# A change to a kernel

A Trainium2 kernel in Tile for eight cores. Each change is traced through the code before it is run; then its result is given, and at the end why.

## The inputs

From the reference program:

~~~python
kernel_name = 'mk_seq_preln_d1_jaxref_r8_27af44'
~~~

The reference program's inputs, by name, type and shape, before any split over the cores:

~~~text
L0_attn_x: bfloat16 [8, 256, 128]
L0_attn_W_xproj: bfloat16 [96, 128]
L0_attn_W_dt: bfloat16 [128, 64]
L0_attn_b_dt: bfloat16 [128]
L0_attn_A_log: bfloat16 [128, 16]
L0_attn_D: bfloat16 [128]
L0_ffn_router_weight: bfloat16 [8, 128]
L0_ffn_ff_pre_act_weight: bfloat16 [8, 512, 128]
L0_ffn_gate_weight: bfloat16 [8, 512, 128]
L0_ffn_ff_post_act_weight: bfloat16 [8, 128, 512]
~~~

## The kernel

This version passes the check below.

~~~python
import math
from contextlib import ExitStack
import ml_dtypes
import numpy as np
import concourse.bass as bass
from concourse import mybir
from concourse.kernels.custom_comms.mesh import tile_mesh_allgather_device
BF = mybir.dt.bfloat16
F32 = mybir.dt.float32
U32 = mybir.dt.uint32
ACT = mybir.ActivationFunctionType
ALU = mybir.AluOpType
AX = mybir.AxisListType
E = mybir.EngineType
GROUPS = [list(range(8))]
CAP, EPS = 640, 1.1920929e-07
DIAG = (False, False)
BANKS = {"ra": 2, "rb": 2, "po": 2}
ORDER = """
selx3:V selx1:P bn_0:V selx0:P ag_0:V lnv_0:S selx2:P ~12 Tw:PE exv_0:S xn_0:V expA:S bn_1:V wdtTc:S ~2 Tx_0:PE
selA3:V selA0:P wc:PE xT_0:S wcc:S bdf:V wBC:V ag_1:V ~2 z_0:PE selA1:V selA2:P wT0:PE lnv_1:S za_0:S bc_0:PE exv_1:S
zm_0:V ze_0:S xn_1:V wT1:PE bcc_0:S mine0:V zl_0:S wT2:PE mine1:S Tx_1:PE dl_0:V snd0:P dgD:V xT_1:S pd01:PE dx_0:V
snd1:P mine2:S Tr:PE px01:PE px02:PE ex01:S snd2:P bt01:V pd02:PE cp02:S xi0:PE pd00:PE z_1:PE sc01:V ex02:S px03:PE
bt02:P px00:PE za_1:S pd03:PE cp00:S bt03:V hc01:P ze_1:S ex03:S bt00:V ~7 bc_1:PE zl_1:S sc02:V zm_1:S cy1:P bcc_1:S
~2 y01:PE dl_1:P ex00:S dx_1:P sc03:V rwT:S ~5 pd13:PE cy2:S hc02:P px13:PE ex13:S pd12:PE px12:PE sc00:V ex12:S
pd10:PE hc03:P y02:PE cp12:S pd11:PE cp13:S bt12:V cy3:P ~3 y03:PE cy0:S hc00:V ex11:S px10:PE bt13:P sc12:V px11:PE
cp10:S y00:PE cp11:S bs0:V ex10:S bt10:V ag0:V x2c0:S sc13:V tbl:S r00:P r10:P h20:V hc13:P bt11:V ~23 xi1:PE Th0:PE
sc10:V hT0:S ~3 p01:PE y13:PE p05:PE pc01:S sc11:V g03:PE hc10:P g00:PE pc05:S p04:PE lm0:PE si00:S p07:PE lg0:V
hc11:V pc04:S y10:PE mx0:V hc12:V ~1 y11:PE si03:S p06:PE dd0:V mi0:V y12:PE th0:S xf0:P pc07:S g07:PE tp0:V tm0:P
bs1:V ea0:P g01:PE tr0:V si07:S ag1:V eb0:P p00:PE te0:V x2c1:V r01:P zs0:V es0:V ua0:P si01:S m00:V ~1 g04:PE r11:P
pc06:S g02:PE da0:V ub0:V m01:P o00:PE db0:V si04:S h21:V p02:PE rc0:V Th1:PE si02:S kw0:V p03:PE m04:V g06:PE m07:P
hT1:S c00:V g05:PE m03:V si06:S lm1:PE o04:PE lg1:S si05:S m02:V g17:PE m06:P o03:PE si17:S c04:V g13:PE mx1:V p12:PE
c03:S mi1:V o02:PE dd1:V si13:S m05:P p14:PE c02:V a03:PE g12:PE th1:S pc14:S g16:PE tm1:V tr1:V o06:PE si12:S xf1:P
tp1:P o05:PE ea1:V te1:P c06:V si16:S es1:P g10:PE ua1:V m12:V o07:PE c05:S g14:PE si10:S zs1:V a05:PE eb1:V o01:PE
da1:V c07:S ub1:V p10:PE db1:V c01:S p16:PE rc1:V si14:S m10:V a07:PE kw1:P cn:PE a01:PE g15:PE pc16:S o12:PE cnc:V
fin0:V p13:PE csd:P m14:V si15:S send0:P o10:PE m16:P c12:V p15:PE pc13:S g11:PE c10:V o14:PE m15:V si11:S p11:PE
o16:PE m13:V c14:S p17:PE m11:V c16:S a14:PE o13:PE a16:PE o15:PE m17:V c13:S c15:S a13:PE o11:PE o17:PE c11:S a15:PE
c17:V a11:PE fin1:V cs:V send1:P cm:V cf:V
"""
def input_shard_spec():
    s = ("core_a", "core_b", "hbm")
    return {
        "L0_attn_x": (s, None, None),
        "L0_ffn_ff_pre_act_weight": (s, None, None),
        "L0_ffn_gate_weight": (s, None, None),
        "L0_ffn_ff_post_act_weight": (s, None, None),
    }
def kernel(tc, ins, outs):
    nc = tc.nc
    bf = lambda a: np.ascontiguousarray(np.asarray(a).astype(ml_dtypes.bfloat16))
    p = np.arange(128)
    sely_d = nc.inline_tensor(bf((p // 16)[:, None] == np.arange(8)[None, :]), "c_sely")
    toks_d = nc.inline_tensor(np.arange(2048, dtype=np.float32), "c_toks")
    x, out = ins["L0_attn_x"], outs[0]
    V, S, P, T = nc.vector, nc.scalar, nc.gpsimd, nc.tensor
    with ExitStack() as st:
        cst = st.enter_context(tc.sbuf_pool(name="cst", bufs=1))
        wk = st.enter_context(tc.sbuf_pool(name="wk", bufs=3))
        ps = st.enter_context(tc.psum_pool(name="ps", bufs=1))
        sb = lambda shape, dt, name: cst.tile(shape, dt, name=name)
        bank = lambda tag, shape=(128, 512), dt=F32, bufs=2: ps.tile(list(shape), dt, tag=tag, name=tag, bufs=bufs)
        S.preload_act_table_set("natural_log_exp_and_others")
        x_sb = sb([128, 2, 128], BF, "x_sb")
        ident = sb([128, 128], BF, "ident")
        sely = sb([128, 8], BF, "sely")
        sel = sb([128, 2048], BF, "sel")
        wx = sb([96, 128], BF, "wx")
        wdt = sb([128, 64], BF, "wdt")
        alog = sb([128, 16], BF, "alog")
        bdt = sb([128, 1], BF, "bdt")
        dcol = sb([128, 1], BF, "dcol")
        rw = sb([8, 128], BF, "rw")
        wraw = [sb([128, 4, 128], BF, f"wraw{q}") for q in range(3)]
        mine = [sb([128, 512], BF, f"mine{q}") for q in range(3)]
        wall = [sb([128, 8, 512], BF, f"wall{q}") for q in range(3)]
        outb = [sb([128, 128], BF, f"outb{j}") for j in range(2)]
        oall = [sb([32, 8, 4, 128], BF, f"oall{j}") for j in range(2)]
        SP = nc.sync
        xv = x[0].rearrange("(j p) d -> j p d", p=128)
        SP.dma_start(x_sb[:, 0, :], xv[0])
        S.dma_start(wdt[:], ins["L0_attn_W_dt"][:, :])
        SP.dma_start(wx[:], ins["L0_attn_W_xproj"][:, :])
        S.dma_start(x_sb[:, 1, :], xv[1])
        SP.dma_start(alog[:], ins["L0_attn_A_log"][:, :])
        S.dma_start(bdt[:], ins["L0_attn_b_dt"][:].rearrange("(p o) -> p o", o=1))
        w1, wg, w2 = (ins["L0_ffn_ff_pre_act_weight"], ins["L0_ffn_gate_weight"], ins["L0_ffn_ff_post_act_weight"])
        SP.dma_start(wraw[0][:], wg[0].rearrange("(c p) h -> p c h", p=128))
        SP.dma_start(wraw[1][:], w1[0].rearrange("(c p) h -> p c h", p=128))
        SP.dma_start(wraw[2][:].rearrange("p a b -> p (a b)"), w2[0])
        SP.dma_start(sely[:], sely_d[:, :])
        SP.dma_start(dcol[:], ins["L0_attn_D"][:].rearrange("(p o) -> p o", o=1))
        SP.dma_start(rw[:], ins["L0_ffn_router_weight"][:, :])
        mytok = sb([128, 2], F32, "mytok")
        SP.dma_start(mytok[:], toks_d[bass.ds(SP.partition_id() * 256, 256)].rearrange("(j p) -> p j", p=128))
        ones = sb([128, 1], BF, "ones")
        cnt = sb([1, 32], F32, "cnt")
        pick = sb([128, 2, 2, 8], BF, "pick")
        call = sb([1, 8, 32], F32, "call")
        csum = sb([1, 8], F32, "csum")
        cmax = sb([1, 1], F32, "cmax")
        over = sb([1, 1], mybir.dt.int32, "over")
        cs = st.enter_context(ExitStack())
        cc = cs.enter_context(tc.collective(replica_groups=GROUPS, shared_outs=[t[:] for t in wall + oall + [call]], sems=4))
        cs.enter_context(tc.manual_schedule(engines={E.DVE, E.Activation, E.Pool, E.PE, E.SP}))
        P.memset(ones[:], 1.0)
        junk = sb([128, 256], BF, "junk")
        V.memset(junk[:], 0.0)
        idf = sb([128, 128], F32, "idf")
        P.iota(idf[:], [[1, 128]], base=0, channel_multiplier=-1, allow_small_or_imprecise_dtypes=True)
        iot = sb([128, 8], F32, "iot")
        P.iota(iot[:], [[1, 8]], base=0, channel_multiplier=0, allow_small_or_imprecise_dtypes=True)
        epst = sb([128, 1], F32, "epst")
        V.memset(epst[:], 1e-5)
        mhalf = sb([128, 1], F32, "mhalf")
        V.memset(mhalf[:], -0.5)
        dA = [[sb([128, 4, 128 + 2 * j], F32, f"dA{j}_{u}") for u in range(4)] for j in range(2)]
        bt = [[sb([128, 4, 128 + 2 * j], BF, f"bt{j}_{u}") for u in range(4)] for j in range(2)]
        for u in range(4):
            V.memset(dA[0][u][:, :, 0:1], 0.0)
            V.memset(dA[1][u][:, :, 0:2], 0.0)
            V.memset(bt[1][u][:, :, 0:1], 0.0)
        V.tensor_scalar(ident[:], idf[:], 0.0, None, ALU.is_equal)
        xln = sb([128, 2, 128], BF, "xln")
        xlnT = sb([128, 256], BF, "xlnT")
        xs = [xlnT[:, 0:128], xlnT[:, 128:256]]
        rstd = [sb([128, 1], F32, f"rstd{j}") for j in range(2)]
        mv = [sb([128, 2], F32, f"mv{j}") for j in range(2)]
        wdtT = sb([64, 128], BF, "wdtT")
        wBC = sb([128, 2, 8, 16], BF, "wBC")
        wcomb = sb([128, 128], BF, "wcomb")
        expA = sb([128, 16], BF, "expA")
        bdf = sb([128, 1], F32, "bdf")
        selA = [sb([128, 32, 16], BF, f"selA{u}") for u in range(4)]
        delta = [sb([128, 128], BF, f"delta{j}") for j in range(2)]
        dx = [sb([128, 128], BF, f"dx{j}") for j in range(2)]
        bc8 = [sb([128, 2, 128], BF, f"bc8{j}") for j in range(2)]
        zc = [sb([128, 128], F32, f"zc{j}") for j in range(2)]
        zr = [sb([128, 128], F32, f"zr{j}") for j in range(2)]
        rwT = sb([128, 8], BF, "rwT")
        diagD = sb([128, 128], BF, "diagD")
        dxr = [[sb([128, 4, 128], BF, f"dxr{j}_{u}") for u in range(4)] for j in range(2)]
        py = [bank(f"py{j}", bufs=1) for j in range(2)]
        fl = lambda t: t[:].rearrange("p a b -> p (a b)")
        v4 = lambda t: t[:].rearrange("p (a b) -> p a b", a=4)
        hs = [[sb([128, 4, 128 + 2 * j], BF, f"h{j}_{u}") for u in range(4)] for j in range(2)]
        hcs = [[sb([128, 4, 128], BF, f"hc{j}_{u}") for u in range(4)] for j in range(2)]
        x2 = [sb([128, 128], F32, f"x2{j}") for j in range(2)]
        h2 = [sb([128, 128], BF, f"h2{j}") for j in range(2)]
        h2T = [sb([128, 128], BF, f"h2T{j}") for j in range(2)]
        kw8 = [sb([128, 8], F32, f"kw8{j}") for j in range(2)]
        acc = [sb([128, 128], F32, f"acc{j}") for j in range(2)]
        diag = [sb([128, 1024], BF, f"diag{j}") if DIAG[j] else None for j in range(2)]
        h2k = [sb([128, 1024], BF, f"h2k{j}") if DIAG[j] else None for j in range(2)]
        bcast = lambda j, k: bc8[j][:, k, :].unsqueeze(1).broadcast_to([128, 4, 128])
        small = (("b1", 6), ("bst", 6), ("mv", 2), ("rs", 1), ("lg", 8), ("m8", 8), ("ixf", 2), ("dl", 8), ("th", 8), ("ta", 8), ("tb", 8), ("ex", 8),
                 ("zs", 1), ("es", 1), ("den", 1), ("t1", 8))
        L = [{n: sb([128, k], F32, f"{n}{j}") for n, k in small} for j in range(2)]
        for j in range(2):
            L[j].update({f"eq{k}": pick[:, j, k, :] for k in range(2)})
        ix = [sb([128, 8], U32, f"ix{j}") for j in range(2)]
        eng = {"V": V, "S": S, "P": P}
        cpy = lambda e, o, i: S.copy(o, i) if e == "S" else eng[e].tensor_copy(o, i)
        pt = {}
        ops = {}
        op = lambda name, fn, alloc=None: ops.__setitem__(name, (fn, alloc))
        wide = ((128, 1024), BF)
        def t_small(b):
            T.transpose(b[:64, :128], wdt[:], ident[:])
            T.transpose(b[:, 128:224], wx[:], ident[:96, :96])
        op("Tw", t_small, ("ra", *wide))
        op("wdtTc", lambda e: cpy(e, wdtT[:], pt["Tw"][:64, :128]))
        op("wc", lambda b: T.matmul(b[:, :128], wx[0:64, :], wdtT[:], start=True, stop=True), ("po",))
        op("wcc", lambda e: cpy(e, wcomb[:], pt["wc"][:, :128]))
        op("wBC", lambda e: cpy(e, wBC[:], pt["Tw"][:, 192:224].rearrange("p (k n) -> p k n", k=2).unsqueeze(2).broadcast_to([128, 2, 8, 16])))
        op("expA", lambda e: S.activation(expA[:], alog[:], ACT.Exp))
        op("bdf", lambda e: cpy(e, bdf[:], bdt[:]))
        for u in range(4):
            op(f"selx{u}", lambda e, u=u: cpy(e, sel[:, u * 512 : (u + 1) * 512].rearrange("p (a b) -> p a b", b=16),
                                              ident[:, u * 32 : (u + 1) * 32].unsqueeze(2).broadcast_to([128, 32, 16])))
        op("dgD", lambda e: eng[e].tensor_tensor(diagD[:], ident[:], dcol[:].broadcast_to([128, 128]), ALU.mult))
        for u in range(4):
            op(f"selA{u}", lambda e, u=u: eng[e].tensor_tensor(
                selA[u][:], ident[:, u * 32 : (u + 1) * 32].unsqueeze(2).broadcast_to([128, 32, 16]),
                expA[:].unsqueeze(1).broadcast_to([128, 32, 16]), ALU.mult))
        def front(j):
            d = L[j]
            op(f"bn_{j}", lambda e: V.bn_stats(d["b1"][:], x_sb[:, j, :]))
            op(f"ag_{j}", lambda e: V.bn_aggr(mv[j][:], d["b1"][:]))
            op(f"lnv_{j}", lambda e: S.activation(rstd[j][:], mv[j][:, 1:2], ACT.Ln, bias=epst[:]))
            op(f"exv_{j}", lambda e: S.activation(rstd[j][:], rstd[j][:], ACT.Exp, scale=-0.5))
            op(f"xn_{j}", lambda e: V.tensor_scalar(xln[:, j, :], x_sb[:, j, :], mv[j][:, 0:1], rstd[j][:], ALU.subtract, ALU.mult))
            op(f"Tx_{j}", lambda b: T.transpose(b[:, :128], xln[:, j, :], ident[:]), ("rb", *wide))
            op(f"xT_{j}", lambda e: cpy(e, xs[j], pt[f"Tx_{j}"][:, :128]))
            op(f"z_{j}", lambda b: T.matmul(b[:, :128], wcomb[:], xs[j], start=True, stop=True), ("po",))
            op(f"za_{j}", lambda e: S.activation(zc[j][:], pt[f"z_{j}"][:, :128], ACT.Abs, bias=bdf[:]))
            op(f"zm_{j}", lambda e: S.activation(zr[j][:], pt[f"z_{j}"][:, :128], ACT.Relu, bias=bdf[:]) if e == "S" else
               V.tensor_scalar(zr[j][:], pt[f"z_{j}"][:, :128], bdf[:], 0.0, ALU.add, ALU.max))
            op(f"ze_{j}", lambda e: S.activation(zc[j][:], zc[j][:], ACT.Exp, scale=-1.0))
            op(f"zl_{j}", lambda e: S.activation(zc[j][:], zc[j][:], ACT.Ln, bias=1.0))
            op(f"dl_{j}", lambda e: eng[e].tensor_tensor(delta[j][:], zr[j][:], zc[j][:], ALU.add))
            op(f"dx_{j}", lambda e: eng[e].tensor_tensor(dx[j][:], delta[j][:], xs[j], ALU.mult))
            def bcmm(b):
                for k in range(2):
                    T.matmul(b[:, k * 128 : (k + 1) * 128], wBC[:, k].rearrange("p a b -> p (a b)"), xs[j], start=True, stop=True)
            op(f"bc_{j}", bcmm, ("rb",))
            op(f"bcc_{j}", lambda e: cpy(e, fl(bc8[j]), pt[f"bc_{j}"][:, :256]))
            def res():
                T.matmul(py[j][:, :128], ident[:], x_sb[:, j, :], start=True, stop=False)
                T.matmul(py[j][:, :128], xs[j], diagD[:], start=False, stop=False)
            op(f"xi{j}", res)
        for j in range(2):
            front(j)
        winc = [None] * 3
        def weights(q):
            def wtr(b):
                for c in range(4):
                    T.transpose(b[:, c * 128 : (c + 1) * 128], wraw[q][:, c, :], ident[:])
            op(f"wT{q}", wtr, ("rb" if q == 1 else "ra", *wide))
            op(f"mine{q}", lambda e: cpy(e, mine[q][:], pt[f"wT{q}"][:, :512]))
            def snd(e):
                winc[q] = cc.remote_dma_broadcast_einops(wall[q][:], mine[q][:], remote_sem=cc.sems[0], repeat="R p f -> S p R f")
                if q == 2:
                    cc.wait_inc(cc.sems[0], sum(winc), acquire=[w[:] for w in wall])
            op(f"snd{q}", snd)
        for q in range(3):
            weights(q)
        op("Tr", lambda b: T.transpose(b[:, :8], rw[:], ident[:8, :8]), ("po", *wide))
        op("rwT", lambda e: cpy(e, rwT[:], pt["Tr"][:, :8]))
        def unit(j, u):
            def pd(b):
                for k in range(4):
                    T.matmul(b[:, k * 128 : (k + 1) * 128], selA[u][:, k * 8 : (k + 1) * 8, :].rearrange("p a b -> p (a b)"), delta[j][:], start=True, stop=True)
            def pdx(b):
                for k in range(4):
                    i = 4 * u + k
                    T.matmul(b[:, k * 128 : (k + 1) * 128], sel[:, i * 128 : (i + 1) * 128], dx[j][:], start=True, stop=True)
            def ymm():
                last = not DIAG[j] and sum(f"y{j}{v}" in done for v in range(4)) == 3
                for k in range(4):
                    i = 4 * u + k
                    T.matmul(py[j][:, i * 8 : (i + 1) * 8], hcs[j][u][:, k, :], sely[:], start=False, stop=last and k == 3)
            op(f"pd{j}{u}", pd, ("ra",))
            op(f"px{j}{u}", pdx, ("rb",))
            op(f"ex{j}{u}", lambda e: S.activation(dA[j][u][:, :, 1 + j :], v4(pt[f"pd{j}{u}"])[:, :, 1 - j :], ACT.Exp, scale=-1.0))
            op(f"cp{j}{u}", lambda e: cpy(e, fl(dxr[j][u]), pt[f"px{j}{u}"][:]))
            op(f"bt{j}{u}", lambda e: eng[e].tensor_tensor(
                bt[j][u][:, :, 2 * j :], dxr[j][u][:] if f"cp{j}{u}" in done else v4(pt[f"px{j}{u}"]), bcast(j, 0), ALU.mult))
            op(f"sc{j}{u}", lambda e: V.tensor_tensor_scan(fl(hs[j][u]), fl(dA[j][u]), fl(bt[j][u]), 0.0, ALU.mult, ALU.add))
            if j == 0:
                op(f"cy{u}", lambda e: cpy(e, bt[1][u][:, :, 1:2], hs[0][u][:, :, 127:128]))
            op(f"hc{j}{u}", lambda e: eng[e].tensor_tensor(hcs[j][u][:], hs[j][u][:, :, 2 * j :], bcast(j, 1), ALU.mult))
            op(f"y{j}{u}", ymm)
        for j in range(2):
            for u in range(4):
                unit(j, u)
        def route(j):
            d = L[j]
            res = lambda: py[j][:, :128]
            op(f"bs{j}", lambda e: V.bn_stats(d["bst"][:], res()))
            op(f"ag{j}", lambda e: V.bn_aggr(d["mv"][:], d["bst"][:]))
            def r0(e):
                if e == "S":
                    S.activation(d["rs"][:], d["mv"][:, 1:2], ACT.Ln, bias=epst[:])
                else:
                    P.tensor_tensor(d["rs"][:], d["mv"][:, 1:2], epst[:], ALU.add)
            def r1(e):
                if e == "S":
                    S.activation(d["rs"][:], d["rs"][:], ACT.Exp, scale=-0.5)
                else:
                    P.tensor_tensor(d["rs"][:], d["rs"][:], mhalf[:], ALU.pow)
            op(f"r0{j}", r0)
            op(f"r1{j}", r1)
            op(f"x2c{j}", lambda e: cpy(e, x2[j][:], res()))
            op(f"h2{j}", lambda e: V.tensor_scalar(h2[j][:], res(), d["mv"][:, 0:1], d["rs"][:], ALU.subtract, ALU.mult))
            op(f"Th{j}", lambda b: T.transpose(b[:, :128], h2[j][:], ident[:]), ("po", *wide))
            op(f"hT{j}", lambda e: cpy(e, h2T[j][:], pt[f"Th{j}"][:, :128]))
            op(f"lm{j}", lambda b: T.matmul(b[:, :8], h2T[j][:], rwT[:], start=True, stop=True), ("po",))
            op(f"lg{j}", lambda e: cpy(e, d["lg"][:], pt[f"lm{j}"][:, :8]))
            op(f"mx{j}", lambda e: V.max(d["m8"][:], d["lg"][:]))
            op(f"mi{j}", lambda e: V.max_index(ix[j][:], d["m8"][:], d["lg"][:]))
            op(f"xf{j}", lambda e: cpy(e, d["ixf"][:], ix[j][:, 0:2]))
            op(f"ea{j}", lambda e: eng[e].tensor_scalar(d["eq0"], iot[:], d["ixf"][:, 0:1], None, ALU.is_equal))
            op(f"eb{j}", lambda e: eng[e].tensor_scalar(d["eq1"], iot[:], d["ixf"][:, 1:2], None, ALU.is_equal))
            op(f"dd{j}", lambda e: eng[e].tensor_scalar(d["dl"][:], d["m8"][:], d["m8"][:, 0:1], None, ALU.subtract))
            op(f"th{j}", lambda e: S.activation(d["th"][:], d["dl"][:], ACT.Tanh, scale=0.5))
            op(f"tp{j}", lambda e: eng[e].tensor_scalar(d["ta"][:], d["th"][:], 1.0, None, ALU.add))
            op(f"tm{j}", lambda e: eng[e].tensor_scalar(d["tb"][:], d["th"][:], -1.0, 1.0, ALU.mult, ALU.add))
            op(f"tr{j}", lambda e: V.reciprocal(d["tb"][:], d["tb"][:]))
            op(f"te{j}", lambda e: eng[e].tensor_tensor(d["ex"][:], d["ta"][:], d["tb"][:], ALU.mult))
            op(f"zs{j}", lambda e: V.reduce_sum(d["zs"][:], d["ex"][:], AX.X))
            op(f"es{j}", lambda e: eng[e].tensor_tensor(d["es"][:], d["ex"][:, 0:1], d["ex"][:, 1:2], ALU.add))
            op(f"da{j}", lambda e: V.scalar_tensor_tensor(d["den"][:], d["zs"][:], EPS, d["es"][:], ALU.mult, ALU.max))
            op(f"db{j}", lambda e: V.scalar_tensor_tensor(d["den"][:], d["den"][:], EPS, d["es"][:], ALU.mult, ALU.max))
            op(f"ua{j}", lambda e: eng[e].tensor_scalar(d["t1"][:], d["eq0"], d["ex"][:, 0:1], None, ALU.mult))
            op(f"ub{j}", lambda e: V.scalar_tensor_tensor(d["t1"][:], d["eq1"], d["ex"][:, 1:2], d["t1"][:], ALU.mult, ALU.add))
            op(f"rc{j}", lambda e: V.reciprocal(d["den"][:], d["den"][:]))
            op(f"kw{j}", lambda e: eng[e].tensor_scalar(kw8[j][:], d["t1"][:], d["den"][:], None, ALU.mult))
        for j in range(2):
            route(j)
        def count(b):
            T.matmul(b[:1, :32], ones[:], pick[:].rearrange("p j k e -> p (j k e)"), start=True, stop=True)
        def csend(e):
            inc = cc.remote_dma_broadcast_einops(call[:], cnt[:], remote_sem=cc.sems[3], repeat="R p f -> S p R f")
            cc.wait_inc(cc.sems[3], inc, acquire=[call[:]])
        op("cn", count, ("po",))
        op("cnc", lambda e: cpy(e, cnt[:], pt["cn"][:1, :32]))
        op("csd", csend)
        op("cs", lambda e: V.reduce_sum(csum[:], call[:].rearrange("p r (g e) -> p e (r g)", e=8), AX.X))
        op("cm", lambda e: V.reduce_max(cmax[:], csum[:], AX.X))
        op("cf", lambda e: V.tensor_scalar(over[:], cmax[:], float(CAP), None, ALU.is_gt))
        op("tbl", lambda e: S.preload_act_table(ACT.Silu))
        sg = [[sb([128, 512], BF, f"sg{j}{e}") for e in range(8)] for j in range(2)]
        pr = {(j, e): sb([128, 512], BF, f"pr{j}{e}") for j in range(2) for e in range(8) if f"pc{j}{e}" in ORDER}
        act = [[sb([128, 512], BF, f"act{j}{e}") for e in range(8)] for j in range(2)]
        ev = {(j, e): sb([128, 128], BF, f"ev{j}{e}") for j in range(2) for e in range(8) if f"c{j}{e}:S" in ORDER}
        chained = [False, False]
        def expert(j, x):
            def mm(b, w, src):
                for c in range(4):
                    T.matmul(b[:, c * 128 : (c + 1) * 128], wall[w][:, x, c * 128 : (c + 1) * 128], src, start=True, stop=True)
            op(f"g{j}{x}", lambda b: mm(b, 0, h2T[j][:]), ("ra",))
            op(f"si{j}{x}", lambda e: S.activation(sg[j][x][:], pt[f"g{j}{x}"][:], ACT.Silu))
            op(f"p{j}{x}", lambda b: mm(b, 1, h2k[j][:, x * 128 : (x + 1) * 128] if DIAG[j] else h2T[j][:]), ("rb",))
            op(f"pc{j}{x}", lambda e: cpy(e, pr[j, x][:], pt[f"p{j}{x}"][:]))
            op(f"m{j}{x}", lambda e: eng[e].tensor_tensor(act[j][x][:], pr[j, x][:] if f"pc{j}{x}" in done else pt[f"p{j}{x}"][:], sg[j][x][:], ALU.mult))
            ch = lambda c: slice(c * 128, (c + 1) * 128)
            if DIAG[j]:
                op(f"dg{j}{x}", lambda e: S.activation(diag[j][:, ch(x)], ident[:], ACT.Copy, scale=kw8[j][:, x : x + 1]) if e == "S" else
                   eng[e].tensor_scalar(diag[j][:, ch(x)], ident[:], kw8[j][:, x : x + 1], None, ALU.mult))
                if x < 2:
                    f4 = slice(x * 512, (x + 1) * 512)
                    op(f"hk{j}{x}", lambda b: T.matmul(b[:], h2[j][:], diag[j][:, f4], start=True, stop=True), ("rb",))
                    op(f"kc{j}{x}", lambda e: cpy(e, h2k[j][:, f4], pt[f"hk{j}{x}"][:]))
                def post():
                    last = sum(f"o{j}{v}" in done for v in range(8)) == 7
                    for c in range(4):
                        T.matmul(py[j][:, :128], act[j][x][:, ch(c)], wall[2][:, x, ch(c)], start=False, stop=last and c == 3)
                op(f"o{j}{x}", post)
            else:
                def post(b):
                    for c in range(4):
                        T.matmul(b[:, :128], act[j][x][:, ch(c)], wall[2][:, x, ch(c)], start=c == 0, stop=c == 3)
                op(f"o{j}{x}", post, ("po",))
                def comb(e):
                    o, k = pt[f"o{j}{x}"][:, :128], kw8[j][:, x : x + 1]
                    if e == "S":
                        S.activation(ev[j, x][:], o, ACT.Copy, scale=k)
                    else:
                        V.scalar_tensor_tensor(acc[j][:], o, k, acc[j][:] if chained[j] else x2[j][:], ALU.mult, ALU.add)
                        chained[j] = True
                def addup():
                    k, n = sum(f"a{j}{v}" in done for v in range(8)), sum(f"a{j}{v}:" in ORDER for v in range(8))
                    T.matmul(py[j][:, 128:256], ident[:], ev[j, x][:], start=k == 0, stop=k == n - 1)
                op(f"c{j}{x}", comb)
                op(f"a{j}{x}", addup)
        def send(j):
            def go(e):
                inc = cc.remote_dma_broadcast_einops(oall[j][:], outb[j][:], remote_sem=cc.sems[1 + j], repeat="R (p q) f -> S p R q f", sizes=dict(q=4))
                cc.wait_inc(cc.sems[1 + j], inc, acquire=[oall[j][:]])
                SP.dma_start(out.rearrange("b (j p q) d -> j p b q d", p=32, q=4)[j], oall[j][:])
            if DIAG[j]:
                op(f"fin{j}", lambda e: cpy(e, outb[j][:], py[j][:, :128]))
            else:
                op(f"fin{j}", lambda e: V.tensor_tensor(outb[j][:], acc[j][:] if chained[j] else x2[j][:], py[j][:, 128:256], ALU.add))
            op(f"send{j}", go)
        for j in range(2):
            for x in range(8):
                expert(j, x)
            send(j)
        done = set()
        for word in ORDER.split():
            if word[0] == "~":
                for _ in range(int(word[1:])):
                    T.matmul(py[0 if "xi1" in done else 1][:, 256:512], junk[:, :128], junk[:], start=True, stop=True)
                continue
            name, _, e = word.partition(":")
            fn, alloc = ops[name]
            if alloc:
                tag, *how = alloc
                pt[name] = bank(tag, *how, bufs=BANKS[tag])
                fn(pt[name])
            elif e == "PE":
                fn()
            else:
                fn(e)
            done.add(name)
        flag = nc.values_load(over[:1, :1], min_val=0, max_val=1)
        cs.close()
        with tc.If(flag > 0), tc.sbuf_pool(name="fb", bufs=1) as fp:
            fb = lambda shape, dt, name: fp.tile(shape, dt, name=name)
            wloc = nc.dram_tensor("wloc", [8, 256], F32)
            wgat = nc.dram_tensor("wgat", [8, 8, 256], F32)
            row = fb([128, 8, 2, 256], F32, "row")
            hit = sel[:].rearrange("p (r t) -> p r t", r=8)
            ctok = row[:, :4].rearrange("p r e t -> p (r e t)")
            P.iota(ctok, [[1, 2048]], base=0, channel_multiplier=0, allow_small_or_imprecise_dtypes=True)
            w8 = fb([128, 2, 8], F32, "w8")
            sw = fb([128, 2, 8], F32, "sw")
            before = [fb([128, 8, 256], BF, f"before{j}") for j in range(2)]
            outf, gall = fb([128, 256], BF, "outf"), fb([128, 8, 256], BF, "gall")
            den, fsel = fb([128, 2], F32, "fden"), fb([128, 2, 8], F32, "fsel")
            rk, ws = fb([128, 2], F32, "rk"), fb([128, 1], F32, "ws")
            for j in range(2):
                d = L[j]
                V.scalar_tensor_tensor(den[:, j : j + 1], d["zs"][:], EPS, d["es"][:], ALU.mult, ALU.max)
                V.reciprocal(den[:, j : j + 1], den[:, j : j + 1])
                V.tensor_tensor(fsel[:, j, :], d["eq0"], d["eq1"], ALU.add)
                V.tensor_scalar(fsel[:, j, :], fsel[:, j, :], -1.0, None, ALU.add)
                V.tensor_scalar(sw[:, j, :], d["t1"][:], den[:, j : j + 1], None, ALU.mult)
                V.tensor_tensor(w8[:, j, :], sw[:, j, :], fsel[:, j, :], ALU.add)
                V.tensor_scalar(fl(before[j]), ctok, mytok[:, j : j + 1], None, ALU.is_lt)
            with nc.allow_non_contiguous_dma("routing weights, token-major to expert-major"):
                for j in range(2):
                    SP.dma_start(wloc[:, j * 128 : (j + 1) * 128].rearrange("e p -> p e"), w8[:, j, :])
            tile_mesh_allgather_device(tc, wgat[:], wloc[:], replica_groups=GROUPS)
            for e in range(8):
                if e % 2 == 0:
                    src = wgat[:, e : e + 2, :].rearrange("r e t -> r (e t)").unsqueeze(0)
                    SP.dma_start(row[:].rearrange("p r e t -> p r (e t)"), src.broadcast_to([128, 8, 512]))
                r = row[:, :, e % 2, :]
                for j in range(2):
                    me = w8[:, j, e : e + 1]
                    V.tensor_scalar(hit, r, me, None, ALU.is_gt)
                    V.reduce_sum(rk[:, 0:1], sel[:], AX.X)
                    V.scalar_tensor_tensor(hit, r, me, before[j][:], ALU.is_equal, ALU.mult)
                    V.reduce_sum(rk[:, 1:2], sel[:], AX.X)
                    V.tensor_tensor(rk[:, 0:1], rk[:, 0:1], rk[:, 1:2], ALU.add)
                    V.tensor_scalar(rk[:, 0:1], rk[:, 0:1], float(CAP), None, ALU.is_lt)
                    V.tensor_tensor(sw[:, j, e : e + 1], sw[:, j, e : e + 1], rk[:, 0:1], ALU.mult)
            for j in range(2):
                V.reduce_sum(ws[:], sw[:, j, :], AX.X)
                V.tensor_scalar(ws[:], ws[:], EPS, None, ALU.max)
                V.reciprocal(ws[:], ws[:])
                V.tensor_scalar(sw[:, j, :], sw[:, j, :], ws[:], None, ALU.mult)
                for e in range(8):
                    bg, bp, bo = bank("ra"), bank("rb"), bank("po")
                    sgt, at = sg[j][e], act[j][e]
                    for c in range(4):
                        ch = slice(c * 128, (c + 1) * 128)
                        T.matmul(bg[:, ch], wall[0][:, e, ch], h2T[j][:], start=True, stop=True)
                        T.matmul(bp[:, ch], wall[1][:, e, ch], h2T[j][:], start=True, stop=True)
                    S.activation(sgt[:], bg[:], ACT.Silu)
                    V.tensor_tensor(at[:], bp[:], sgt[:], ALU.mult)
                    for c in range(4):
                        ch = slice(c * 128, (c + 1) * 128)
                        T.matmul(bo[:, :128], at[:, ch], wall[2][:, e, ch], start=c == 0, stop=c == 3)
                    dst = outf[:, j * 128 : (j + 1) * 128] if e == 7 else x2[j][:]
                    V.scalar_tensor_tensor(dst, bo[:, :128], sw[:, j, e : e + 1], x2[j][:], ALU.mult, ALU.add)
            tile_mesh_allgather_device(tc, gall[:], outf[:], "R p f -> S p R f", replica_groups=GROUPS)
            SP.dma_start(out.rearrange("b (j p) d -> p b j d", p=128), gall[:].rearrange("p b (j d) -> p b j d", j=2))
~~~

## The check

Each version is built for the chip and then run in the instruction-level simulator with its race detector on. The run must end, and the outputs must be finite and agree with the reference within bounds. A version can fail by a data race, a semaphore race, a deadlock, NaN or inf, wrong values, a read of memory that it has not written, or a refusal by the build. The simulator fills memory that was never written with NaN and refuses most reads of bytes that still belong to an earlier tile. Tile gives a tile its slot at its first write; tiles of one tag take their slots in the order in which the code first writes them, while other ready work may be reordered; a deadlock over slots is found when the kernel is built.

## Change 1, to the kernel above

~~~diff
--- before.py
+++ after.py
@@ -186,8 +186,8 @@
             d = L[j]
             op(f"bn_{j}", lambda e: V.bn_stats(d["b1"][:], x_sb[:, j, :]))
             op(f"ag_{j}", lambda e: V.bn_aggr(mv[j][:], d["b1"][:]))
-            op(f"lnv_{j}", lambda e: S.activation(rstd[j][:], mv[j][:, 1:2], ACT.Ln, bias=epst[:]))
-            op(f"exv_{j}", lambda e: S.activation(rstd[j][:], rstd[j][:], ACT.Exp, scale=-0.5))
+            op(f"lnv_{j}", lambda e: P.tensor_scalar(rstd[j][:], mv[j][:, 1:2], 1e-5, -0.5, ALU.add, ALU.pow))
+            op(f"exv_{j}", lambda e: None)
             op(f"xn_{j}", lambda e: V.tensor_scalar(xln[:, j, :], x_sb[:, j, :], mv[j][:, 0:1], rstd[j][:], ALU.subtract, ALU.mult))
             op(f"Tx_{j}", lambda b: T.transpose(b[:, :128], xln[:, j, :], ident[:]), ("rb", *wide))
             op(f"xT_{j}", lambda e: cpy(e, xs[j], pt[f"Tx_{j}"][:, :128]))
~~~

### Trace

1. The diff has one hunk, inside `front(j)`, run for j = 0 and 1.
   - `lnv_{j}` was a ScalarE `ACT.Ln` into `rstd[j]` with `bias=epst[:]`. It becomes `P.tensor_scalar(rstd[j][:], mv[j][:, 1:2], 1e-5, -0.5, ALU.add, ALU.pow)` on GpSimd, with the same [128,1] F32 output and the same [128,1] F32 input.
   - `exv_{j}` was a ScalarE `ACT.Exp` on `rstd[j]` in place. It becomes `lambda e: None`.
   - No pool tag, PSUM bank, explicit semaphore or shape is altered.

2. Dispatch. `ORDER` still holds `lnv_0:S`, `exv_0:S`, `lnv_1:S` and `exv_1:S`. Both ops have `alloc` None and `e` equal to "S", so the loop reaches `fn(e)`. The new lambda ignores `e` and names `P` itself. The `exv` call returns None, which the loop does not use, and `done.add(name)` follows. No code tests `lnv` or `exv` in `done`. The label S therefore selects nothing.

3. Closure. `d = L[j]` and `j` belong to the call `front(j)`, so each lambda sees its own j: trip 0 uses `rstd[0]`, `mv[0]`; trip 1, the last, uses `rstd[1]`, `mv[1]`. `P` is bound to `nc.gpsimd` before `front` is defined.

4. Is the operand legal on GpSimd? `mv` and `rstd` come from `sb(...)`, which is the SBUF pool `cst`, so the rule in the Trainium skill's page "PSUM — Partial Sum Buffer" that GpSimd cannot touch PSUM is not met. Both start on 4-byte multiples: column 1 of an F32 pair is 4 bytes in. A two-op `tensor_scalar` with immediates already goes to this engine as `tm0:P`, with `-1.0, 1.0, ALU.mult, ALU.add`. `ALU.pow` on this engine appears in `r1` as `P.tensor_tensor(..., mhalf[:], ALU.pow)`, reached by `r10:P` and `r11:P`. The combination of pow with an immediate is not itself printed elsewhere, and the Trainium skill does not say whether it is refused. Each half is shown accepted, so a small residual risk stays.

5. Is the value right? Before: Ln(var + 1e-5), then Exp(-0.5 · that), which is (var + 1e-5)^-0.5. After: add 1e-5 first, then pow with -0.5, the same quantity. `V.memset(epst[:], 1e-5)` confirms the constant. Operand order: op0 is add with 1e-5, op1 is pow with scalar -0.5 as exponent, the sense that `r1` uses with `mhalf` as second operand. The base is a variance plus 1e-5, positive, so no NaN arises from a negative base. `rstd` remains F32 and needs no second step, so the empty `exv` leaves no Ln value behind.

6. Who orders the new producer with its neighbours? `mv[0]` is written by `ag_0:V`, traced before `lnv_0`; `rstd[0]` is read by `xn_0:V`, traced after it. Both become cross-engine edges, V to P and P to V, on ordinary pool tiles, which the tile framework tracks by access; `selx0:P` feeding PE and `r10:P` feeding `h20:V` are edges of the same kind. The removed in-place read on S takes its own edge with it, and no hand-written wait refers to it.

7. Can the Pool queue close a cycle? By hand, for j = 0: the Pool order is `ones`, two iotas, `selx1`, `selx0`, `lnv_0`, `selx2`, `selA0`. `lnv_0` waits on `ag_0`, whose V prefix is the memsets, `ident`, `selx3`, `bn_0`. Of these `ident` needs Pool's `idf` iota, which is ahead of `lnv_0`. For j = 1: `lnv_1` follows `selA2:P` and precedes `snd0:P`; it waits on `ag_1:V`, which follows `wBC:V` (needs `Tw`) and `xn_0:V` (needs `lnv_0`, earlier on Pool). `selA2` needs `expA:S`, and S no longer waits on `ag_0` before it. Each edge points back in trace order, so no loop exists. `snd0` waits behind `lnv_1`, which is only delay.

8. A GpSimd instruction reading partitions that another core wrote in the preceding one is a hazard by the page "GPSIMD Engine Reference". `lnv_j` reads `mv[j]`, written by VectorE, and works partition by partition, so that case does not arise.

9. ScalarE tables: `S.preload_act_table_set("natural_log_exp_and_others")` still stands before `expA`, `za`, `ze`, `zl`, and `tbl:S` loads Silu later. Removing two functions from the stream changes no later requirement. `epst` is still read by `r0`, so nothing is left unused that matters.

10. Weighing: no fault was found. The riskiest new access is the GpSimd write of `rstd[j]` read by `xn_j` on VectorE; tracked tile access in trace order closes it. The remaining doubt is pow with an immediate on GpSimd. The forecast is a pass.

Verdict before the run: it passes the check (chance of passing: 90 in 100).

### Result

The version was refused by the build.

~~~text
AssertionError: tensor_scalar on nc.gpsimd: op0=add and op1=pow must each be one of bypass, add, subtract, mult, max, min, is_equal, is_gt, is_ge, is_le, is_lt, the Pool engine's TENSOR_SCALAR op set (neuron-cc: NCC_IXCG966 "Instruction engine check failed (Pool)"; a bit-vector op pair is a Vector-engine-only form there, NCC_IBIR766). not_equal and the bit-vector ops run on nc.vector.tensor_scalar; divide, pow, mod and abs_max on neither engine's tensor_scalar
~~~

## Trying a fix

The message refuses a `tensor_scalar` on `nc.gpsimd` with op0=add and op1=pow: `pow` is outside the op set allowed there, and it adds that neither engine's `tensor_scalar` takes `pow`. Only the changed `lnv_{j}` line issues that pair, first when `ORDER` reaches `lnv_0:S`; `lnv_1` would repeat it. Step 4 of the trace inferred acceptance from `tm0:P` and from `r1`, but `r1` is a `tensor_tensor`, a different instruction. No other printed `tensor_scalar` uses `pow`. A repair that keeps the work on GpSimd has to compute (variance + 1e-5)^-0.5 without that form. `r0` and `r1` already do so with `epst` and `mhalf`, both F32 [128, 1] in SBUF like `rstd[j]`, in two instructions. The emptied `exv_{j}` offers the place for the second; VectorE also refuses `pow` in `tensor_scalar`, so it is no alternative for that form.

~~~diff
--- before.py
+++ after.py
@@ -187,6 +187,6 @@
             op(f"bn_{j}", lambda e: V.bn_stats(d["b1"][:], x_sb[:, j, :]))
             op(f"ag_{j}", lambda e: V.bn_aggr(mv[j][:], d["b1"][:]))
-            op(f"lnv_{j}", lambda e: P.tensor_scalar(rstd[j][:], mv[j][:, 1:2], 1e-5, -0.5, ALU.add, ALU.pow))
-            op(f"exv_{j}", lambda e: None)
+            op(f"lnv_{j}", lambda e: P.tensor_tensor(rstd[j][:], mv[j][:, 1:2], epst[:], ALU.add))
+            op(f"exv_{j}", lambda e: P.tensor_tensor(rstd[j][:], rstd[j][:], mhalf[:], ALU.pow))
             op(f"xn_{j}", lambda e: V.tensor_scalar(xln[:, j, :], x_sb[:, j, :], mv[j][:, 0:1], rstd[j][:], ALU.subtract, ALU.mult))
             op(f"Tx_{j}", lambda b: T.transpose(b[:, :128], xln[:, j, :], ident[:]), ("rb", *wide))
~~~

Both forms match `r00:P` and `r10:P` of the passing kernel in operation, dtype and shape, so the build should accept them. `epst` and `mhalf` are written by VectorE before `bn_0`. The new `exv_j` reads partitions that the same Q7 core wrote in `lnv_j`, and `xn_j` follows it in `ORDER`. On Pool it sits behind `selx2` for j = 0 and before `snd0` for j = 1, with no backward edge. A later fault hidden by the refusal is a small risk. Chance of passing: 94 in 100.

The patched version passed the check.

The run confirms that the build accepts the `tensor_tensor` pair at `lnv_j` and `exv_j` and that the outputs agree with the reference; the patched version was not run on a chip. The patch cures the fault and keeps the change's aim, the work off ScalarE. It gives up the single fused instruction and the immediates. The add alone could likely have stayed a `tensor_scalar` with `1e-5`, which no run tested.

## Why change 1 failed

The deciding rule is in the build's message: the Pool engine's `tensor_scalar` has its own list of ALU ops, and `pow` is not in it. The message cites neither an operand nor a dtype as the reason. Before the change `lnv_{j}` and `exv_{j}` were ScalarE activations, outside that list, and the power in `r1` was protected by its tensor form, with the exponent read from `mhalf`.

On a chip. The build refuses this version, so no program exists and nothing reaches a chip.

The trace in hindsight. Step 4 went wrong where it wrote "Each half is shown accepted". The second half was not shown for this form: the precedent belongs to another instruction, and op sets are checked per instruction and engine.

The printed code gave a hint. `r0` and `r1` split the same arithmetic into two `P.tensor_tensor` calls and spend a constant tile, `mhalf`, on the exponent, and no `tensor_scalar` of the kernel before the change uses `pow` on either engine. That hint suggests the limit but does not state it. The patched version, which follows that split, passes.

Step 4 did name the gap, "pow with an immediate", yet attached it to the immediate rather than to the instruction, and step 10 left it as a small doubt. Steps 2, 3 and 5 hold against the code on dispatch, closure and arithmetic, and steps 6 and 7 on ordering, but they concern a program that was never built.

To carry over. When a change puts an ALU op into a different instruction form or onto a different engine, check that op against the list for that instruction on that engine. By the message, neither GpSimd nor VectorE takes `pow` in `tensor_scalar`; `pow` accepted in `tensor_tensor` says nothing about `pow` in `tensor_scalar`.
